# A change to a kernel

A Trainium2 kernel in raw Bass. Each change is traced through the code before it is run; then its result is given, and at the end why.

## The inputs

From the reference program:

~~~python
kernel_name = 'mk_audio_tower_d1_tok_audfeat512_r4_d92cd5'
~~~

The reference program's inputs, by name, type and shape:

~~~text
x: float32 [16, 750, 128]
L0_tok_W1: float32 [128, 512]
L0_tok_b1: float32 [512]
L0_tok_W2: float32 [512, 512]
L0_tok_b2: float32 [512]
L0_tok_W3: float32 [512, 1]
L0_tok_b3: float32 [1]
L0_attn_gamma: float32 [128]
L0_attn_beta: float32 [128]
L0_attn_wq1: float32 [512, 128]
L0_attn_wqd: float32 [512, 3]
L0_attn_wk1: float32 [512, 128]
L0_attn_wkd: float32 [512, 3]
L0_attn_wv1: float32 [512, 128]
L0_attn_wvd: float32 [512, 3]
L0_attn_wout: float32 [128, 512]
L0_ffn_gate_w: float32 [128, 16]
L0_ffn_w1: float32 [16, 128, 512]
L0_ffn_b1: float32 [16, 512]
L0_ffn_w2: float32 [16, 512, 128]
L0_ffn_b2: float32 [16, 128]
L0_ffn_sw1: float32 [128, 512]
L0_ffn_sb1: float32 [512]
L0_ffn_sw2: float32 [512, 128]
L0_ffn_sb2: float32 [128]
~~~

## The kernel

This version passes the check below. Parts that the changes do not touch are left out, as marked.

~~~python
import concourse.bass as bass
from concourse import mybir
from contextlib import ExitStack
F32 = mybir.dt.float32
F32R = mybir.dt.float32r
I32 = mybir.dt.int32
U32 = mybir.dt.uint32
BF16 = mybir.dt.bfloat16
ALU = mybir.AluOpType
ACT = mybir.ActivationFunctionType
AX_X = mybir.AxisListType.X
B, T, C = 16, 750, 128
N = T // 2
PT_ = 125
TT_, NT = T // PT_, N // PT_
D = 512
DC = D // 128
HEADS, DH = 8, 64
E = 16
TOK = B * N
CAP = TOK // E
NE = N + 1
# ... lines 23 to 28 stand in the diff
    if isinstance(value, int) and value <= 0:
        return
    eng.wait_ge(sem, value)
def wait_apart(eng, sem, value, passed):
    wait(eng, sem, value)
    if not isinstance(value, int):
        eng.sem_inc(passed, 1)
def cap(value, most):
    return min(value, most) if isinstance(value, int) else value
def valid(m):
    return not isinstance(m, int) or 0 <= m < B
def build(nc, x, tW1, tb1, tW2, tb2, tW3, tb3, gamma, beta, wq1, wqd, wk1, wkd, wv1, wvd, wout,
          gate_w, ew1, eb1, ew2, eb2, sw1, sb1, sw2, sb2, out):
    ctx = ExitStack()
    with ctx:
        ctx.enter_context(nc.allow_non_contiguous_dma(reason="short vectors, once"))
        def sb(name, shape, dt=F32):
            return ctx.enter_context(nc.sbuf_tensor(name, shape, dt))
        mid = ctx.enter_context(ExitStack())
        def sbm(name, shape, dt=F32):
            return mid.enter_context(nc.sbuf_tensor(name, shape, dt))
        def sem(name):
            return ctx.enter_context(nc.semaphore(name))
        z_dram = nc.dram_tensor("z_scratch", (2 * B, N), F32, kind="Internal").ap()
        table = nc.dram_tensor("token_table", (TOK, ROW), F32, kind="Internal").ap()
        table_b = table.rearrange("(b n) c -> b n c", n=N)
        bank = [ctx.enter_context(nc.psum_tensor(f"bank{i}", [128, 512], F32)) for i in range(8)]
        ident = sb("ident", [128, 128])
        gammac = sb("gammac", [128, 1])
        betac = sb("betac", [128, 1])
        sb1c = sb("sb1c", [128, DC])
        mhalf = sb("mhalf", [PT_, NT])
        probsT = sb("probsT", [128, 2 * N])
# ... lines 62 to 67 stand in the diff
        Hall = sb("Hall", [PT_, B, NT, C])
        sb2b = sb("sb2b", [PT_, C])
        SW2 = sb("SW2", [128, DC, 128])
        SW1 = sb("SW1", [128, D])
        qkd = sbm("qkd", [128, 2, DC, 3])
        vd = sbm("vd", [128, DC, 3])
        WQKT = sbm("WQKT", [128, 2, 2, D], F32R)
        WVT = sbm("WVT", [128, 2, D], F32R)
        WOT = sbm("WOT", [128, DC, 128])
        gate = sbm("gate", [128, E])
        nbias = sbm("nbias", [PT_, HEADS, N])
        grid0 = sbm("grid0", [PT_, N])
        grid1 = sbm("grid1", [PT_, N])
        csT = sbm("csT", [PT_, 2 * TT_, B])
        PASSES = ((0, 0), (0, 1), (1, 0))
        at = [0, DC * D, DC * D + 3 * D, DC * D + 4 * D]
        W2 = tTall[:, at[0]:at[1]].rearrange("p (k n) -> p k n", n=D)
        wraw = tTall[:, at[1]:at[2]].rearrange("p (n m d) -> p n m d", n=3, m=DC)
        woraw = tTall[:, at[2]:at[3]]
        out_rows = out.rearrange("b n c -> (b n) c")
        with ExitStack() as one:
            def sb_(name, shape, dt=F32):
                return one.enter_context(nc.sbuf_tensor(name, shape, dt))
            def sem(name):
                return one.enter_context(nc.semaphore(name))
            W1 = sb_("W1", [128, D])[:]
            W1hl = sb_("W1hl", [128, 2, D], F32R)
            W2hl = sb_("W2hl", [128, 2, DC, D], F32R)
            w3c = sb_("w3c", [128, DC])
            ones_k = sb_("ones_k", [128, 32])
            zacc = sb_("zacc", [128, 4, N])
            b1c = sb_("b1c", [128, DC])
            b2c = sb_("b2c", [128, DC])
            b3c = sb_("b3c", [B, 1])
            dist = sb_("dist", [PT_, N])
            zrow = sb_("zrow", [B, T])
            imp = sb_("imp", [B, T])
            isum = sb_("isum", [B, 2])
            ones_t = sb_("ones_t", [B, T])
            cs = sb_("cs", [B, T + 1])
            X = sb_("X", [PT_, 2, TT_, C])
# ... lines 109 to 113 left out
            diff = sb_("diff", [128, 128], I32)
# ... lines 115 to 122 left out
            s_sm = sem("s_same_expert_steps")
# ... lines 124 to 150 left out
            def _(sp):
# ... lines 152 to 156 left out
                sp.dma_start(b3c[:], tb3.rearrange("(o n) -> o n", o=1).broadcast_to([B, 1])).then_inc(s_w, 16)
                for n, w in enumerate((wq1, wk1, wv1)):
                    sp.dma_start(wraw[:, n], w.rearrange("(m p) d -> p m d", p=128)).then_inc(s_w2, 16)
                for n, w in enumerate((wqd, wkd)):
# ... lines 161 to 169 left out
                sp.dma_start(sb2b[:], sb2.rearrange("(o n) -> o n", o=1).broadcast_to([PT_, C])).then_inc(s_w2, 16)
# ... lines 171 to 190 left out
            def _(pool):
# ... lines 192 to 206 left out
                for h, slope in enumerate(slopes(HEADS)):
                    nc.gpsimd.tensor_scalar(nbias[:, h], dist[:], slope, None, ALU.mult).then_inc(s_pool, 1)
                    pool.wait_ge(s_pool, 9 + 2 * h)
                    nc.gpsimd.affine_select(out=nbias[:, h], in_=nbias[:, h], compare_op=ALU.is_ge, fill=MASKED,
                                            base=N - PT_, pattern=[[-1, N]], channel_multiplier=1).then_inc(s_pool, 1)
                nc.gpsimd.iota(diff[:], pattern=[[-1, 128]], base=128, channel_multiplier=1).then_inc(s_sm, 1)
                pool.wait_ge(s_sm, 3)
                nc.gpsimd.affine_select(out=before[:], in_=same[:], compare_op=ALU.is_gt, fill=0.0, base=0,
                                        pattern=[[1, 128]], channel_multiplier=-1).then_inc(s_bf, 1)
                pool.wait_ge(s_w2, 16 * OTHER_W)
                nc.gpsimd.tensor_scalar(qkd[:, 0], qkd[:, 0], -(DH ** -0.5), None, ALU.mult).then_inc(s_prep, 1)
            @block.tensor
            def _(pe):
                def layer1(g, p):
                    pe.wait_ge(s_xt, 2 * g + 2)
                    for m in range(DC):
                        wait(pe, s_g1, 4 * g + (m == DC - 1))
                        for n, (a, b) in enumerate(PASSES):
# ... lines 225 to 227 left out
                def layer2(g, p, ms):
                    pe.wait_ge(s_hs, 4 * g + 4)
                    for m in ms:
                        wait(pe, s_g2, 4 * g + m - 1)
                        for k in range(DC):
                            for n, (a, b) in enumerate(PASSES):
# ... lines 234 to 319 left out
            def _(dve):
# ... lines 321 to 347 left out
                    dve.wait_ge(s_setup, 4 + n)
                    nc.vector.tensor_tensor(W2hl[:, 1, :, half], W2[:, :, half], W2hl[:, 0, :, half],
                                            ALU.subtract).then_inc(s_ws, 1)
                dve.wait_ge(s_w2l, 16)
                split_w2(0)
                split_h(0, 0)
                dve.wait_ge(s_w, 16 * TOK_W)
                nc.vector.memset(ones_k[:], 1.0).then_inc(s_w3, 1)
                def weigh(g, s, i):
                    p = s % 2
                    for c in range(DC):
                        dve.wait_ge(s_g2, 4 * g + c + 1)
                        if c == 0:
                            wait(dve, s_z, i)
                            nc.vector.tensor_scalar(zacc[:, s], h2[:, p, 0], w3c[:, 0:1], None,
                                                    ALU.mult).then_inc(s_za, 1)
                        else:
                            dve.wait_ge(s_za, 4 * g + c)
                            nc.vector.scalar_tensor_tensor(out=zacc[:, s], in0=h2[:, p, c], scalar=w3c[:, c:c + 1],
                                                           in1=zacc[:, s], op0=ALU.mult, op1=ALU.add).then_inc(s_za, 1)
                def copy_z(i):
                    dve.wait_ge(s_z, i + 1)
                    wait(dve, s_zs, 16 * i)
                    nc.vector.tensor_copy(zsb[:], bank[6][:, :N]).then_inc(s_zc, 1)
                def two_batches(i):
                    for s in range(4):
                        g, p = 4 * i + s, s % 2
                        split_x(g + 1, 1 - p)
                        if isinstance(g, int) and g == 0:
                            split_w2(1)
                        if not isinstance(g, int) or g > 0:
                            weigh(g - 1, (s - 1) % 4, i if s else i - 1)
                        if s == 2 and not (isinstance(i, int) and i == 0):
                            copy_z(i - 1)
                        split_h(g + 1, 1 - p)
                two_batches(0)
                dve.wait_ge(s_sm, 1)
# ... lines 385 to 390 stand in the diff
                copy_z(B // 2 - 1)
                dve.wait_ge(s_sig, 1)
                nc.vector.tensor_scalar(imp[:], imp[:], TEMP, None, ALU.add).then_inc(s_zsum, 1)
                dve.wait_ge(s_zsum, 1)
                nc.vector.reduce_sum(isum[:, 0:1], imp[:], AX_X).then_inc(s_zsum, 1)
                dve.wait_ge(s_zsum, 2)
                nc.vector.reciprocal(isum[:, 1:2], isum[:, 0:1]).then_inc(s_zsum, 1)
                dve.wait_ge(s_zsum, 3)
                nc.vector.tensor_scalar(imp[:], imp[:], isum[:, 1:2], float(N), ALU.mult, ALU.mult).then_inc(s_zsum, 1)
                dve.wait_ge(s_zsum, 4)
                dve.wait_ge(s_pool, 8)
                nc.vector.tensor_tensor_scan(cs[:, 1:T + 1], ones_t[:], imp[:], 0.0, ALU.mult,
                                             ALU.add).then_inc(s_zsum, 1)
                dve.wait_ge(s_cp, 1)
                nc.vector.tensor_copy(csT[:].rearrange("p k b -> p (k b)"), bank[4][:PT_, :2 * TT_ * B])
        with ExitStack() as two:
            def sb_(name, shape, dt=F32):
                return two.enter_context(nc.sbuf_tensor(name, shape, dt))
            def sem(name):
                return two.enter_context(nc.semaphore(name))
            FIRST, LAST = -3, B + 1
            XPAD = N + 2
            XE = XPAD + 1
            SEG = (N, N + PT_, 0)
            LN = 7
            PW = 2 * N + 3
            TW = N + PT_
            X2 = sb_("X2", [PT_, 2, TT_, C])
            csb = sb_("csb", [PT_, 2 * TT_])
            cellmax = sb_("cellmax", [PT_, 2, N])
            overlap = sb_("overlap", [PT_, 2, N])
            Wt = sb_("Wt", [PT_, TT_, N])
            lnstat = sb_("lnstat", [PT_, NT, 6])
            lnmv = sb_("lnmv", [PT_, NT, 2])
            lnve = sb_("lnve", [PT_, NT])
            lnr = sb_("lnr", [PT_, NT])
            gstat = sb_("gstat", [PT_, NT, 6])
# ... lines 428 to 506 left out
            block = two.enter_context(nc.Block())
# ... lines 508 to 513 left out
            def _(sp):
                def body(b, u):
# ... lines 516 to 520 left out
                    if valid(m):
# ... lines 522 to 525 left out
                        sp.dma_start(probsT[m // 2 * E:(m // 2 + 1) * E, m % 2 * N:(m % 2 + 1) * N], pTs[:]
# ... lines 527 to 543 left out
            def _(pe):
# ... lines 545 to 556 left out
                def transpose_probs(b, c, q):
# ... lines 558 to 560 left out
                    for half, blocks in enumerate((((0, 0), (1, 0), (2, 0)), ((1, 1), (2, 1), (2, 2)))):
                        wait(pe, (s_pt0, s_pt1)[half], 2 * n + q)
                        for k, (i, j) in enumerate(blocks):
# ... lines 564 to 588 left out
                def project_qk(m, c, u):
                    pe.wait_ge(s_xt, m + 1)
                    for n, g in enumerate((G0, G1)):
# ... lines 592 to 599 left out
                        for n_, (a, x_) in enumerate(PASSES):
# ... lines 601 to 603 left out
                def project_v(m, c, u):
                    pe.wait_ge(s_qk, 8 * m + 2 * c + 1)
                    for n_, (a, x_) in enumerate(PASSES):
# ... lines 607 to 697 left out
                for n, (src, _) in enumerate(split_weights + [(woraw.rearrange("p (m d) -> p m d", m=DC), WOT)]):
# ... lines 699 to 703 left out
            def _(act):
                def exps(b, c, part):
                    n, r = 4 * b + c, c % 2
                    for k, (i, q) in enumerate(ORDER[part]):
                        w = (i + 1) * PT_
                        act.wait_ge(s_s, 6 * n + 2 * part + k + 1)
                        nc.scalar.activation(P[:, 2 * r + q, SEG[i]:SEG[i] + w], P[:, 2 * r + q, SEG[i]:SEG[i] + w],
                                             ACT.Exp, bias=nmax[:, 2 * r + q, i:i + 1], scale=-1.0,
                                             accum_out=psum_[:, r, i, q:q + 1]).then_inc(s_ex, 1)
                def copy_probs(b, c, q):
                    n, r = 4 * b + c, c % 2
                    wait(act, s_o, n - 1)
                    for half, w in enumerate((TW if q else N, TW)):
# ... lines 717 to 725 left out
                def body(b, u):
                    for h in range(HEADS):
# ... lines 728 to 777 left out
                        if isinstance(b, int) and (b, h) == (-2, 0):
                            for n, (_, dst) in enumerate(split_weights):
# ... lines 780 to 786 left out
            def _(pool):
# ... lines 788 to 792 left out
                def rsqrt(ve, r, mv, grow_, eps, s, n):
                    nc.gpsimd.tensor_scalar(ve[:], mv[:, :, 1], grow_, eps, ALU.mult, ALU.add).then_inc(s, 1)
                    pool.wait_ge(s, n + 1)
                    nc.gpsimd.tensor_tensor(r[:], ve[:], mhalf[:], ALU.pow).then_inc(s, 1)
                def ln_apply(dst, m, mv, r, s, n):
                    nc.gpsimd.tensor_tensor(dst[:, :, 0:C], Hall[:, m], mv[:, :, 0:1].broadcast_to([PT_, NT, C]),
                                            ALU.subtract).then_inc(s, 1)
                    pool.wait_ge(s, n + 3)
                    nc.gpsimd.tensor_tensor(dst[:, :, 0:C], dst[:, :, 0:C],
                                            r[:, :, None].broadcast_to([PT_, NT, C]), ALU.mult).then_inc(s, 1)
# ... lines 803 to 826 left out
            def _(dve):
# ... lines 828 to 833 left out
                def biased_max(b, c, part):
# ... lines 835 to 838 left out
                    for i, q in ORDER[part]:
                        w, at = (i + 1) * PT_, 0 if i else 2 * PT_
                        nc.vector.tensor_tensor_reduce(
                            out=P[:, 2 * r + q, SEG[i]:SEG[i] + w], in0=bS[q][:PT_, at:at + w],
                            in1=nbias[:, 2 * c + q, (2 - i) * PT_:N], scale=1.0, scalar=MASKED, op0=ALU.add,
                            op1=ALU.min, accum_out=nmax[:, 2 * r + q, i:i + 1]).then_inc(s_s, 1)
                def body(b, u):
                    for h in range(HEADS):
                        c, part = h // 2, h % 2
                        if isinstance(b, int) and (b, h) == (-2, 0):
                            for n, (_, dst) in enumerate(split_weights):
# ... lines 850 to 853 left out
                        if part == 1 and valid(m):
# ... lines 855 to 857 left out
                            nc.vector.tensor_tensor(OT[:, d].rearrange("p (t i) -> p t i", i=PT_),
                                                    bO[:, :N].rearrange("p (t i) -> p t i", i=PT_),
                                                    PT[:, d % 2, 1:4, N:TW], ALU.mult).then_inc(s_o, 1)
# ... lines 861 to 863 left out
                        if part == 1 and valid(m):
                            n = 4 * m + d
                            dve.wait_ge(s_vt0, n + 1)
                            nc.vector.scalar_tensor_tensor(out=tap1[:, 2], in0=G0[:, 1:N + 1], scalar=vd[:, d, 1:2],
                                                           in1=tap0[:, 2], op0=ALU.mult, op1=ALU.add
# ... lines 869 to 871 left out
                            nc.vector.scalar_tensor_tensor(out=VT[:], in0=G0[:, 2:N + 2], scalar=vd[:, d, 2:3],
                                                           in1=tap1[:, 2], op0=ALU.mult, op1=ALU.add
                                                           ).then_inc(s_vt, 1)
                        m, d = pair_before(b, c, 1)
                        if part == 0 and valid(m):
# ... lines 877 to 880 left out
                            nc.vector.tensor_copy(precw[:, d % 2], prec[:, d % 2, :, :, None].broadcast_to(
# ... lines 882 to 884 left out
                        if p in (0, 2, 4, 6) and valid(m):
                            for q in range(2):
# ... lines 887 to 889 left out
                                nc.vector.scalar_tensor_tensor(out=tap1[:, q], in0=ps[:, 1:N + 1],
                                                               scalar=qkd[:, q, d, 1:2], in1=tap0[:, q],
                                                               op0=ALU.mult, op1=ALU.add).then_inc(s_t1, 1)
                                dve.wait_ge(s_t1, n + 1)
                                wait(dve, s_sp, 8 * (m - 1) + 2 * d + 2)
                                nc.vector.scalar_tensor_tensor(out=QK[:, q, d], in0=ps[:, 2:N + 2],
                                                               scalar=qkd[:, q, d, 2:3], in1=tap1[:, q],
                                                               op0=ALU.mult, op1=ALU.add).then_inc(s_qk, 1)
                        if h == 0 and valid(b - 2):
                            m = b - 2
                            dve.wait_ge(s_le, m + 1)
                            nc.vector.reduce_sum(lsum[:], lg[:], AX_X).then_inc(s_lf, 1)
# ... lines 902 to 904 left out
                            nc.vector.tensor_tensor(row[:, :, C:ROW], lg[:],
                                                    lrec[:, :, None].broadcast_to([PT_, NT, E]),
                                                    ALU.mult).then_inc(s_lf, 1)
# ... lines 908 to 925 left out
                            nc.vector.tensor_tensor(xnThl[:, u, 1, 2:XPAD], xnT[:], xnThl[:, u, 0, 2:XPAD],
                                                    ALU.subtract).then_inc(s_xt, 1)
                        if h == 1 and valid(b - 2):
                            m = b - 2
                            dve.wait_ge(s_pp, m + 1)
                            wait(dve, s_ps, 16 * m)
                            nc.vector.tensor_copy(pTs[:], G1[:E, :N]).then_inc(s_pc, 1)
                        if h == 1 and valid(b + 3):
                            m = b + 3
                            wait(dve, s_wt, 6 * m)
                            nc.vector.tensor_copy(csb[:], csT[:, :, m]).then_inc(s_csb, 1)
                        if h == 3 and valid(b - 1):
                            m, base = b - 1, LN * (b - 1)
                            dve.wait_ge(s_wo, m + 1)
                            wait(dve, s_gp, 4 * m)
                            nc.vector.tensor_tensor(Hall[:, m], Hall[:, m],
                                                    G2[:PT_, :NT * C].rearrange("p (t c) -> p t c", c=C),
                                                    ALU.add).then_inc(s_g, 1)
                            wait_apart(dve, s_g, base + 1, s_on[0])
                            ln_stats(lambda t: Hall[:, m, t], gstat, gmv, s_g, base + 1)
                        if h == 7 and valid(b - 1):
                            m = b - 1
                            dve.wait_ge(s_lp, m + 1)
                            nc.vector.reduce_max(lmax[:], G1[:PT_, :NT * E].rearrange("p (t e) -> p t e", e=E),
                                                 AX_X).then_inc(s_lm, 1)
                            dve.wait_ge(s_lm, 2 * m + 1)
                            nc.vector.tensor_tensor(lg[:], G1[:PT_, :NT * E].rearrange("p (t e) -> p t e", e=E),
                                                    lmax[:, :, None].broadcast_to([PT_, NT, E]),
                                                    ALU.subtract).then_inc(s_lm, 1)
                bodies(dve, body)
        mid.close()
        EW1 = sb("EW1", [128, 2, D])
        EW2 = sb("EW2", [128, 2, DC, C])
        EB1 = sb("EB1", [128, 2, DC])
        EB2 = sb("EB2", [PT_, 2, C])
        with ExitStack() as three:
            def sb_(name, shape, dt=F32):
# ... lines 963 to 970 stand in the diff
            NSUB = 5
            SLOT = PT_ // NSUB
            NA = CAP // SLOT
            AW = 16
            COLS = TILES * PAIRS * E
            GE = 8
            NG = E // GE
            ROUND = 1.5 * 2.0 ** 23
            HALF = COLS // 2
            HOT_HALF = 3 + NA + SLOT
            HOT = 2 * HOT_HALF
            HOT_LISTS = HOT + NG + 1
# ... lines 983 to 994 stand in the diff
            ties = sb_("ties", [128, 2 * N])
            room = sb_("room", [128, 2])
            chosen = sb_("chosen", [128, 2 * N])
            place = sb_("place", [128, 2 * N])
            ones_r = sb_("ones_r", [128, 2 * N])
            quot = sb_("quot", [PT_, COLS])
            fa = sb_("fa", [PT_, COLS], BF16)
            fb = sb_("fb", [PT_, COLS], BF16)
            pidx = sb_("pidx", [PT_, 1])
            hotA = sb_("hotA", [PT_, COLS // GE, AW, GE], BF16)
            hotB = sb_("hotB", [PT_, SLOT, COLS], BF16)
            diagi = sb_("diagi", [128, GE], I32)
            diag = sb_("diag", [128, GE])
            picked = sb_("picked", [128, NG, SLOT, GE])
            lists = sb_("lists", [128, NG, SLOT])
            listT = sb_("listT", [SLOT, NG, AW, GE])
            spread = sb_("spread", [SLOT, 2 * PT_ - SLOT])
            slots = sb_("slots", [128, N])
            ends = sb_("ends", [128, TILES])
            passed = sb_("passed", [128, N])
            tile_of = sb_("tile_of", [128, E])
            ids = [[sb_(f"ids{r}_{k}", [PT_, 1], U32) for k in range(NT)] for r in range(RING)]
            tok = sb_("tok", [PT_, RING, NT, ROW])
            tokT = sb_("tokT", [128, 2, N])
            hE = sb_("hE", [128, 2, DC, N])
            score = sb_("score", [PT_, 2, NT])
            yE = sb_("yE", [PT_, 2, NT, C])
            CHOSEN_B, LIST_B, SMALL_B, IDX_B = (bank[0], bank[1]), (bank[3], bank[4]), bank[5], bank[1]
            SH_B, SY_B = (bank[6], bank[7]), bank[2]
            H_BANKS, TOK_B, Y_B = (0, 1, 3, 4), bank[5], (bank[2], bank[6])
            s_c = sem("s_pool_consts2")
            s_i = sem("s_dve_consts2")
            s_h = sem("s_shared_h_in_psum")
            s_hr = sem("s_shared_h_ready")
            s_y = sem("s_shared_y_in_psum")
            s_yc = sem("s_shared_y_copied")
            s_yr = sem("s_shared_sum_ready")
            s_out = [sem(f"s_shared_stored{u}") for u in range(RS)]
            s_hb = sem("s_shared_bias_added")
            s_n = sem("s_count_ready")
            s_tot = sem("s_total_in_psum")
            s_thr = sem("s_threshold_steps")
# ... lines 1037 to 1054 left out
            block = three.enter_context(nc.Block())
# ... lines 1056 to 1062 left out
            def load_expert(eng, e, u):
# ... lines 1064 to 1066 left out
                eng.dma_start(EB2[:, u], eb2[e].rearrange("(o n) -> o n", o=1).broadcast_to([PT_, C])
# ... lines 1068 to 1081 left out
            def _(pool):
# ... lines 1083 to 1094 left out
                def add_bias(b):
                    nc.gpsimd.tensor_tensor(Hall[:, b], Hall[:, b], sb2b[:, None, :].broadcast_to([PT_, NT, C]),
                                            ALU.add).then_inc(s_hb, 1)
                def add_shared(b):
                    pool.wait_ge(s_yc, b + 1)
                    pool.wait_ge(s_hb, b + 1)
                    nc.gpsimd.tensor_tensor(oS[:, b % RS], oS[:, b % RS], Hall[:, b], ALU.add).then_inc(s_yr, 1)
# ... lines 1102 to 1107 left out
                def scatter(e, r):
                    pool.wait_ge(s_ys, NT * (e + 1))
                    wait_apart(pool, s_sc, 16 * NT * e, s_on[1])
                    for k in range(NT):
                        nc.gpsimd.indirect_dma_start(
                            out=out_rows, out_offset=bass.IndirectOffsetOnAxis(ap=ids[r][k][:, 0:1], axis=0),
                            in_=yE[:, r % 2, k], in_offset=None, compute_op=ALU.add,
# ... lines 1115 to 1122 left out
                    add_shared(b)
                for b in range(B - RS, B):
                    pool.wait_ge(s_out[b % RS], 16 * (b // RS + 1))
                def turn(i):
                    for r in range(RING):
                        e = RING * i + r
                        scatter(e, r)
                        if exists(e + AHEAD):
                            gather(e + AHEAD, (r + AHEAD) % RING)
                turns(pool, turn)
                pool.wait_ge(s_sc, 16 * NT * E)
                for r in range(RING):
                    pool.wait_ge(s_ga[r], 16 * NT * (E // RING))
            @block.tensor
            def _(pe):
                def shared(n):
                    turn, q = n // 4, n % 4
                    if q < 2 and turn < B:
                        b = turn
                        for m in (2 * q, 2 * q + 1):
                            wait(pe, s_hr, 4 * b + m - 1)
                            nc.tensor.matmul(SH_B[m % 2][:, :N], SW1[:, m * 128:(m + 1) * 128],
                                             tTall[:, b * N:(b + 1) * N], start=True, stop=True).then_inc(s_h, 1)
                    if q >= 2 and turn > 0:
                        b = turn - 1
                        if q == 2:
                            pe.wait_ge(s_hr, 4 * b + 4)
                            wait(pe, s_yc, b)
                        for i in range(6 * (q - 2), 6 * (q - 1)):
                            t, k = i // DC, i % DC
                            last = nc.tensor.matmul(SY_B[:PT_, t * C:(t + 1) * C],
                                                    hS[:, b % 2, k, t * PT_:(t + 1) * PT_], SW2[:, k],
                                                    start=(k == 0), stop=(k == DC - 1))
                        if q == 3:
                            last.then_inc(s_y, 1)
                def shared_units(first, end):
                    for n in range(first, end):
# ... lines 1160 to 1167 stand in the diff
                pe.wait_ge(s_sel, 2)
                nc.tensor.matmul(SMALL_B[:, 2:3], same[:], cnt[:, 1:2], start=True, stop=True)
                nc.tensor.matmul(SMALL_B[:, 3:4], before[:], cnt[:, 2:3], start=True, stop=True).then_inc(s_m, 1)
                shared_units(done + 1, done + 4)
                pe.wait_ge(s_sel, 8)
                nc.tensor.matmul(SMALL_B[:, 4:5], before[:], place[:, 2 * N - 1:2 * N], start=True,
                                 stop=True).then_inc(s_m, 1)
                pe.wait_ge(s_sel, 9)
                for j in range(TILES):
                    last = nc.tensor.transpose(CHOSEN_B[j // 3][:PT_, (j % 3) * 128:(j % 3 + 1) * 128],
                                               chosen[:, j * PT_:(j + 1) * PT_], ident[:])
                last.then_inc(s_m, 1)
                shared_units(done + 4, done + 10)
                hotA2 = hotA[:].rearrange("p c a e -> p (c a e)")
                def collect(j, first, final):
                    for pair in range(PAIRS):
                        for g in range(NG):
                            c0 = j * PAIRS * E + pair * E + g * GE
                            last = nc.tensor.matmul(LIST_B[g][:, 0:SLOT * GE], hotA2[:, c0 * AW:(c0 + GE) * AW],
                                                    hotB[:, :, c0:c0 + GE], start=first and pair == 0,
                                                    stop=final and pair == PAIRS - 1)
                    return last
                pe.wait_ge(s_hot, HOT_HALF)
                pe.wait_ge(s_c, 3)
                for j in range(TILES // 2):
                    collect(j, j == 0, False)
                shared_units(done + 10, done + 13)
                pe.wait_ge(s_hot, HOT)
                for j in range(TILES // 2, TILES):
                    last = collect(j, False, j == TILES - 1)
                last.then_inc(s_m, 1)
                pe.wait_ge(s_hot, HOT_LISTS)
                for g in range(NG):
                    last = nc.tensor.transpose(SMALL_B[:SLOT, 8 + g * 128:8 + (g + 1) * 128], lists[:, g], ident[:])
# ... lines 1202 to 1208 stand in the diff
                    nc.tensor.matmul(IDX_B[:PT_, :NT * E], spread[:, at:at + PT_],
                                     listT[:, :, a:NA:NSUB].rearrange("b g k e -> b k g e"),
                                     start=(a == 0), stop=False)
                for k in range(NT):
                    last = nc.tensor.matmul(IDX_B[:PT_, k * E:(k + 1) * E], passed[:, k * PT_:(k + 1) * PT_],
                                            tile_of[:], start=False, stop=(k == NT - 1))
                last.then_inc(s_m, 1)
                shared_units(done + 13, UNITS)
                def transpose_tokens(e, r, turn):
                    pe.wait_ge(s_ga[r], 16 * NT * (turn + 1))
                    wait(pe, s_tc, e)
                    for k in range(NT):
                        last = nc.tensor.transpose(TOK_B[:, k * PT_:(k + 1) * PT_], tok[:, r, k, 0:C],
                                                   ident[:PT_, :PT_])
                    last.then_inc(s_tp, 1)
                def turn(i):
                    for r in range(RING):
                        e, u = RING * i + r, r % 2
                        pe.wait_ge(s_ew[u], 16 * 4 * (2 * i + r // 2 + 1))
                        pe.wait_ge(s_tc, e + 1)
                        for m in range(DC):
                            nc.tensor.matmul(bank[H_BANKS[m]][:, :N], EW1[:, u, m * 128:(m + 1) * 128], tokT[:, u],
                                             start=True, stop=True).then_inc(s_eh, 1)
                        if exists(e + 1):
                            transpose_tokens(e + 1, (r + 1) % RING, i + (r == RING - 1))
                        pe.wait_ge(s_ehr, 4 * e + 4)
                        wait(pe, s_yb, e - 1)
                        for t in range(NT):
                            for k in range(DC):
                                last = nc.tensor.matmul(Y_B[u][:PT_, t * C:(t + 1) * C],
                                                        hE[:, u, k, t * PT_:(t + 1) * PT_], EW2[:, u, k],
                                                        start=(k == 0), stop=(k == DC - 1))
                        last.then_inc(s_ey, 1)
                transpose_tokens(0, 0, 0)
                pe.wait_ge(s_idx, 1)
                pe.wait_ge(s_yc, B)
                turns(pe, turn)
            @block.scalar
            def _(act):
                def gelu_shared(b):
                    u = b % 2
                    for m in range(DC):
                        act.wait_ge(s_h, 4 * b + m + 1)
                        if m == 0:
                            wait(act, s_y, b - 1)
                        nc.scalar.activation(hS[:, u, m], SH_B[m % 2][:, :N], ACT.Gelu_apprx_tanh,
                                             bias=sb1c[:, m:m + 1]).then_inc(s_hr, 1)
                def copy_shared(b):
                    act.wait_ge(s_y, b + 1)
                    wait(act, s_out[b % RS], 16 * (b // RS))
                    nc.scalar.copy(oS[:, b % RS], SY_B[:PT_, :NT * C].rearrange("p (t c) -> p t c", c=C)
                                   ).then_inc(s_yc, 1)
                for b in range(B + 1):
                    if b < B:
                        gelu_shared(b)
                    if b > 0:
                        copy_shared(b - 1)
                def turn(i):
                    for r in range(RING):
                        e, u = RING * i + r, r % 2
                        for m in range(DC):
                            act.wait_ge(s_eh, 4 * e + m + 1)
                            nc.scalar.activation(hE[:, u, m], bank[H_BANKS[m]][:, :N], ACT.Gelu_apprx_tanh,
                                                 bias=EB1[:, u, m:m + 1]).then_inc(s_ehr, 1)
# ... lines 1273 to 1304 stand in the diff
                                        accum_out=cnt[:, 2:3]).then_inc(s_sel, 1)
                dve.wait_ge(s_sel, 2)
                dve.wait_ge(s_c, 1)
                nc.vector.tensor_tensor_scan(ties[:], ones_r[:], tied[:], 0.0, ALU.mult, ALU.add).then_inc(s_sel, 1)
                dve.wait_ge(s_m, 1)
                nc.vector.tensor_scalar(room[:, 0:1], SMALL_B[:, 2:3], -1.0, float(CAP), ALU.mult,
                                        ALU.add).then_inc(s_sel, 1)
                dve.wait_ge(s_sel, 4)
                nc.vector.tensor_tensor(room[:, 1:2], room[:, 0:1], SMALL_B[:, 3:4], ALU.subtract).then_inc(s_sel, 1)
                dve.wait_ge(s_sel, 5)
                nc.vector.scalar_tensor_tensor(out=ties[:], in0=ties[:], scalar=room[:, 1:2], in1=tied[:],
                                               op0=ALU.is_le, op1=ALU.mult).then_inc(s_sel, 1)
                dve.wait_ge(s_sel, 6)
                nc.vector.tensor_tensor(chosen[:], over[:], ties[:], ALU.add).then_inc(s_sel, 1)
                dve.wait_ge(s_sel, 7)
                nc.vector.tensor_tensor_scan(place[:], ones_r[:], chosen[:], 0.0, ALU.mult, ALU.add).then_inc(s_sel, 1)
                dve.wait_ge(s_sel, 8)
                dve.wait_ge(s_m, 2)
                nc.vector.scalar_tensor_tensor(out=chosen[:], in0=place[:], scalar=SMALL_B[:, 4:5], in1=chosen[:],
                                               op0=ALU.add, op1=ALU.mult).then_inc(s_sel, 1)
                nc.vector.tensor_scalar(ends[:], place[:, PT_ - 1::PT_], SMALL_B[:, 4:5], None,
                                        ALU.add).then_inc(s_end, 1)
                dve.wait_ge(s_m, 3)
                dve.wait_ge(s_c, 2)
                for n in range(2):
                    half = slice(n * HALF, (n + 1) * HALF)
                    nc.vector.tensor_scalar(quot[:, half], CHOSEN_B[n][:PT_, :HALF], 1.0 / SLOT,
                                            -(1.0 + SLOT // 2) / SLOT, ALU.mult, ALU.add).then_inc(s_hot, 1)
                    dve.wait_ge(s_hot, HOT_HALF * n + 1)
                    nc.vector.tensor_scalar(fa[:, half], quot[:, half], ROUND, -ROUND, ALU.add,
                                            ALU.add).then_inc(s_hot, 1)
                    dve.wait_ge(s_hot, HOT_HALF * n + 2)
                    nc.vector.scalar_tensor_tensor(out=fb[:, half], in0=fa[:, half], scalar=-float(SLOT),
                                                   in1=CHOSEN_B[n][:PT_, :HALF], op0=ALU.mult,
                                                   op1=ALU.add).then_inc(s_hot, 1)
                    for a in range(NA):
                        nc.vector.tensor_scalar(hotA[:, n * HALF // GE:(n + 1) * HALF // GE, a], fa[:, half].rearrange("p (c e) -> p c e", e=GE),
                                                float(a), pidx[:, 0:1], ALU.is_equal, ALU.mult).then_inc(s_hot, 1)
                    dve.wait_ge(s_hot, HOT_HALF * n + 3)
                    for b in range(SLOT):
                        nc.vector.tensor_scalar(hotB[:, b, half], fb[:, half], float(b + 1), None,
                                                ALU.is_equal).then_inc(s_hot, 1)
# ... lines 1347 to 1353 stand in the diff
                    if j == 0:
                        nc.vector.tensor_scalar(passed[:], slots[:], ends[:, 0:1], None, ALU.is_ge).then_inc(s_end, 1)
# ... lines 1356 to 1362 stand in the diff
                        "p (b e) -> p b e", e=GE), diag[:, None, :].broadcast_to([128, SLOT, GE]),
                        ALU.mult).then_inc(s_hot, 1)
                dve.wait_ge(s_hot, HOT_LISTS - 1)
                nc.vector.reduce_sum(lists[:].rearrange("p g b -> p (g b)"),
                                     picked[:].rearrange("p g b e -> p (g b) e"), AX_X).then_inc(s_hot, 1)
                dve.wait_ge(s_m, 5)
                nc.vector.tensor_copy(listT[:].rearrange("b g a e -> b (g a e)"), SMALL_B[:SLOT, 8:8 + E * AW]
                                      ).then_inc(s_hot, 1)
                dve.wait_ge(s_m, 6)
                nc.vector.tensor_copy(idx[:].rearrange("p e k -> p k e"), IDX_B[:PT_, :NT * E].rearrange(
                    "p (k e) -> p k e", e=E)).then_inc(s_idx, 1)
                def take_ids(e, r):
                    for k in range(NT):
                        last = nc.vector.tensor_copy(ids[r][k][:], idx[:, e, k:k + 1])
                    last.then_inc(s_id, 1)
                def take_tokens(e, r):
                    dve.wait_ge(s_tp, e + 1)
                    nc.vector.tensor_copy(tokT[:, r % 2], TOK_B[:, :N]).then_inc(s_tc, 1)
                    wait(dve, s_ys, NT * (e - 1))
                    nc.vector.tensor_copy(score[:, r % 2], tok[:, r, :, bass.ds(C + e, 1)].rearrange(
                        "p k o -> p (k o)")).then_inc(s_scr, 1)
                def turn(i):
                    for r in range(RING):
                        e, u = RING * i + r, r % 2
                        if exists(e + 1):
                            take_tokens(e + 1, (r + 1) % RING)
                        dve.wait_ge(s_ey, e + 1)
                        dve.wait_ge(s_scr, e + 1)
                        wait(dve, s_sc, 16 * NT * (e - 1))
                        nc.vector.tensor_tensor(yE[:, u], Y_B[u][:PT_, :NT * C].rearrange(
                            "p (t c) -> p t c", c=C), EB2[:, u, None, :].broadcast_to([PT_, NT, C]),
                            ALU.add).then_inc(s_yb, 1)
                        dve.wait_ge(s_yb, e + 1)
                        for k in range(NT):
                            nc.vector.tensor_scalar(yE[:, u, k], yE[:, u, k], score[:, u, k:k + 1], None,
                                                    ALU.mult).then_inc(s_ys, 1)
                        if exists(e + AHEAD):
                            wait(dve, s_sc, 16 * NT * e)
# ... lines 1401 to 1411 left out
def kernel(**inputs):
# ... lines 1413 to 1422 left out
    for i, (shape, dtype) in enumerate(_OUTS):
# ... lines 1424 to 1429 left out
~~~

## The check

Each version is built for the chip and then run in the instruction-level simulator with its race detector on. The run must end, and the outputs must be finite and agree with the reference within bounds. A version can fail by a data race, a semaphore race, a deadlock, NaN or inf, wrong values, a read of memory that it has not written, or a refusal by the build. The simulator fills memory that was never written with NaN and refuses most reads of bytes that still belong to an earlier tile.

## Change 1, to the kernel above

~~~diff
--- before.py
+++ after.py
@@ -23,6 +23,7 @@
 ROW = C + E
 TEMP, EPS = 1e-5, 1e-5
 MASKED = 3.4028234663852886e38
+BITS = 30
 def slopes(heads):
     return [2.0 ** (-8.0 * (h + 1) / heads) for h in range(heads)]
 def wait(eng, sem, value):
@@ -62,6 +63,7 @@
         idx = sb("idx", [PT_, E, NT], U32)
         thr = sb("thr", [128, 1], I32)
         cnt = sb("cnt", [128, 4])
+        tries = sb("tries", [128, BITS // 2, 3], I32)
         same = sb("same", [128, 128])
         before = sb("before", [128, 128])
         tTall = sb("tTall", [128, TOK])
@@ -385,6 +387,9 @@
                 nc.vector.tensor_scalar(diff[:], diff[:], E - 1, None, ALU.bitwise_and).then_inc(s_sm, 1)
                 dve.wait_ge(s_sm, 2)
                 nc.vector.tensor_scalar(same[:], diff[:], 0.0, None, ALU.is_equal).then_inc(s_sm, 1)
+                for n in range(BITS // 2):
+                    for k in range(3):
+                        nc.vector.memset(tries[:, n, k:k + 1], (k + 1) << (BITS - 2 - 2 * n)).then_inc(s_sm, 1)
                 with dve.Fori(1, B // 2) as i:
                     two_batches(i)
                 weigh(2 * B - 1, 3, B // 2 - 1)
@@ -963,8 +968,7 @@
                 return three.enter_context(nc.sbuf_tensor(name, shape, dt))
             def sem(name):
                 return three.enter_context(nc.semaphore(name))
-            TOPBIT = 29
-            STEPS = TOPBIT + 1
+            STEPS = BITS // 2
             RS = 3
             TILES = T // PT_
             PAIRS = B // 2
@@ -983,12 +987,12 @@
             AHEAD = 3
             RING = 4
             UNITS = 4 * (B + 1)
-            STEP_UNITS = [(k + 1) * 46 // STEPS for k in range(STEPS)]
+            STEP_UNITS = [(k + 1) * 45 // STEPS for k in range(STEPS)]
             SHARED_BEFORE = 13
             hS = sb_("hS", [128, 2, DC, N])
             oS = sb_("oS", [PT_, RS, NT, C])
-            step = sb_("step", [128, 2], I32)
-            cand = sb_("cand", [128, 1], I32)
+            reached = sb_("reached", [128, 3])
+            cand = sb_("cand", [128, 3], I32)
             grow = sb_("grow", [128, 1], I32)
             over = sb_("over", [128, 2 * N])
             tied = sb_("tied", [128, 2 * N])
@@ -1160,8 +1164,8 @@
                         shared(n)
                 done = 0
                 for k in range(STEPS):
-                    pe.wait_ge(s_n, k + 1)
-                    nc.tensor.matmul(SMALL_B[:, 0:1], same[:], cnt[:, 0:1], start=True, stop=True).then_inc(s_tot, 1)
+                    pe.wait_ge(s_n, 3 * k + 3)
+                    nc.tensor.matmul(SMALL_B[:, 8:11], same[:], cnt[:, 0:3], start=True, stop=True).then_inc(s_tot, 1)
                     shared_units(done, STEP_UNITS[k])
                     done = STEP_UNITS[k]
                 shared_units(done, done + 1)
@@ -1202,7 +1206,7 @@
                 last.then_inc(s_m, 1)
                 pe.wait_ge(s_hot, HOT_LISTS + 1)
                 pe.wait_ge(s_c, 7)
-                pe.wait_ge(s_i, 3)
+                pe.wait_ge(s_i, 4)
                 pe.wait_ge(s_end, TILES + 1)
                 for a in range(NSUB):
                     at = PT_ - SLOT - a * SLOT
@@ -1273,32 +1277,32 @@
                 turns(act, turn)
             @block.vector
             def _(dve):
-                def count(n):
-                    nc.vector.tensor_scalar(over[:], probsT[:], cand[:, 0:1].bitcast(F32), 0.0, ALU.is_ge, ALU.add,
-                                            accum_out=cnt[:, 0:1]).then_inc(s_n, 1)
-                def decide(n, k):
+                def count():
+                    for k, flags in enumerate((over, tied, ties)):
+                        nc.vector.tensor_scalar(flags[:], probsT[:], cand[:, k:k + 1].bitcast(F32), 0.0, ALU.is_ge,
+                                                ALU.add, accum_out=cnt[:, k:k + 1]).then_inc(s_n, 1)
+                def decide(n):
                     dve.wait_ge(s_tot, n + 1)
-                    nc.vector.scalar_tensor_tensor(out=grow[:], in0=SMALL_B[:, 0:1], scalar=float(CAP),
-                                                   in1=step[:, k:k + 1], op0=ALU.is_ge, op1=ALU.mult).then_inc(s_thr, 1)
+                    nc.vector.tensor_scalar(reached[:], SMALL_B[:, 8:11], float(CAP), float(1 << (BITS - 2 - 2 * n)),
+                                            ALU.is_ge, ALU.mult).then_inc(s_thr, 1)
                     dve.wait_ge(s_thr, 4 * n + 1)
-                    nc.vector.scalar_tensor_tensor(out=cand[:], in0=grow[:], scalar=thr[:, 0:1],
-                                                   in1=step[:, 1 - k:2 - k], op0=ALU.bitwise_or,
-                                                   op1=ALU.bitwise_or).then_inc(s_thr, 1)
+                    with nc.allow_low_precision(reason="a sum of three equal powers of two or zeros, exact"):
+                        nc.vector.reduce_sum(grow[:], reached[:], AX_X).then_inc(s_thr, 1)
+                    dve.wait_ge(s_thr, 4 * n + 2)
                     if n < STEPS - 1:
-                        dve.wait_ge(s_thr, 4 * n + 2)
-                        count(n + 1)
+                        nc.vector.scalar_tensor_tensor(out=cand[:], in0=tries[:, n + 1], scalar=thr[:, 0:1],
+                                                       in1=grow[:, 0:1].broadcast_to([128, 3]), op0=ALU.bitwise_or,
+                                                       op1=ALU.bitwise_or).then_inc(s_thr, 1)
+                        dve.wait_ge(s_thr, 4 * n + 3)
+                        count()
                     nc.vector.tensor_tensor(thr[:], thr[:], grow[:], ALU.bitwise_or).then_inc(s_thr, 1)
-                    nc.vector.tensor_scalar(step[:, k:k + 1], step[:, 1 - k:2 - k], 1, None,
-                                            ALU.logical_shift_right).then_inc(s_thr, 1)
-                    dve.wait_ge(s_thr, 4 * n + 4)
+                    dve.wait_ge(s_thr, 4 * n + (4 if n < STEPS - 1 else 3))
                 nc.vector.memset(thr[:], 0).then_inc(s_i, 1)
-                nc.vector.memset(cand[:], 1 << TOPBIT).then_inc(s_i, 1)
-                nc.vector.memset(step[:, 0:1], 1 << TOPBIT).then_inc(s_i, 1)
-                nc.vector.memset(step[:, 1:2], 1 << (TOPBIT - 1)).then_inc(s_i, 1)
-                dve.wait_ge(s_i, 4)
-                count(0)
+                nc.vector.tensor_copy(cand[:], tries[:, 0]).then_inc(s_i, 1)
+                dve.wait_ge(s_i, 2)
+                count()
                 for n in range(STEPS):
-                    decide(n, n % 2)
+                    decide(n)
                 nc.vector.tensor_scalar(over[:], probsT[:], thr[:, 0:1].bitcast(F32), 0.0, ALU.is_gt, ALU.add,
                                         accum_out=cnt[:, 1:2]).then_inc(s_sel, 1)
                 nc.vector.tensor_scalar(tied[:], probsT[:], thr[:, 0:1].bitcast(F32), 0.0, ALU.is_equal, ALU.add,
@@ -1347,7 +1351,7 @@
                 dve.wait_ge(s_c, 5)
                 nc.vector.tensor_scalar(diagi[:], diagi[:], GE - 1, None, ALU.bitwise_and).then_inc(s_i, 1)
                 nc.vector.tensor_scalar(tile_of[:], same[:, 0:E], float(PT_), None, ALU.mult).then_inc(s_i, 1)
-                dve.wait_ge(s_i, 5)
+                dve.wait_ge(s_i, 3)
                 nc.vector.tensor_scalar(diag[:], diagi[:], 0.0, None, ALU.is_equal).then_inc(s_i, 1)
                 for j in range(TILES):
                     dve.wait_ge(s_end, j + 1)
@@ -1356,7 +1360,7 @@
                     else:
                         nc.vector.scalar_tensor_tensor(out=passed[:], in0=slots[:], scalar=ends[:, j:j + 1],
                                                        in1=passed[:], op0=ALU.is_ge, op1=ALU.add).then_inc(s_end, 1)
-                dve.wait_ge(s_i, 7)
+                dve.wait_ge(s_i, 5)
                 dve.wait_ge(s_m, 4)
                 for g in range(NG):
                     nc.vector.tensor_tensor(picked[:, g], LIST_B[g][:, :SLOT * GE].rearrange(
~~~

### Trace

**Step 1: the hunks, in order.**
1. `BITS = 30` is a module constant.
2. `tries` is a new outer SBUF tile, [128, 15, 3] I32, 180 bytes per partition.
3. In the first phase DVE adds 45 `memset`s into `tries`, each incrementing `s_sm`.
4. `TOPBIT` goes and `STEPS` falls from 30 to 15.
5. `STEP_UNITS` ends at 45 instead of 46. `step` goes, `reached` [128, 3] F32 comes, and `cand` grows to [128, 3].
6. On PE, the wait on `s_n` becomes 3k+3, and the matmul takes `cnt[:, 0:3]` into `SMALL_B[:, 8:11]` (bank 5).
7. The PE wait on `s_i` goes from 3 to 4.
8. `count` and `decide` are rewritten, and the `s_i` set-up shrinks from four increments to two.
9. The DVE waits on `s_i` go from 5 to 3 and from 7 to 5.

**Step 2: `s_sm`.** Pool waits for 3 before reading `same`. The increments are the `iota` (1), the `bitwise_and` after `dve.wait_ge(s_sm, 1)` (2), `same` after the wait for 2 (3), then the memsets, 4 to 48. Could a memset stand in for `same` and release Pool early? The memsets follow `same` on one DVE queue, which the Trainium skill's PSUM page calls strict FIFO. The values 1 and 2 are also gated, so the third increment is that of `same`. No printed wait names a value above 3, so the extra 45 satisfy nothing by accident.

**Step 3: the contents of `tries`.** The value is `(k + 1) << (28 - 2n)`. For n=0 this gives 1, 2 and 3 times 2^28; for n=7, the same times 2^14; for n=14, 1, 2 and 3. All have two significant bits, are exact in fp32, and lie below 2^31. The loops write all 45 words. The first read is `tensor_copy(cand[:], tries[:, 0])` in the third block, two block ends later. The tile belongs to the outer `ctx`, so closing `one` or `mid` does not free it. Its growth is 180 bytes; the totals of the first two phases cannot be formed from the printed lines.

**Step 4: set-up and the first count.** `memset(thr)` brings `s_i` to 1 and the copy into `cand` to 2; `dve.wait_ge(s_i, 2)` covers both before `count()`. The three tensor_scalars read `probsT` and one column each of `cand`, bitcast to F32, and write `over`, `tied` and `ties`, all [128, 2N]. Their accumulators go to `cnt` columns 0, 1 and 2. Outputs are disjoint, so none needs a wait on its neighbour. Is `ties` declared? It is, lower in the same allocation list and before the block.

**Step 5: the PE side.** For k=0 PE waits `s_n` ≥ 3, for k=7 ≥ 24, for k=14 ≥ 45. DVE calls `count()` once at start and in `decide(0)` to `decide(13)`, 15 calls times 3, so 45. The next count is issued only after `decide` has waited `s_tot`, so 3k+3 names exactly the third increment of call k. The matmul contracts 128 partitions, giving [128, 3] in one bank; `start=True` clears flags over bank 5, where no accumulation is open. DVE reads only columns 8 to 10, which were written. Could the next matmul overwrite them during that read? It needs the next count, which follows `wait_ge(s_thr, 4n+1)`. The later transposes into `SMALL_B[:SLOT, 8...]` come after `HOT_LISTS`, far behind.

**Step 6: `decide`, by numbers.**
- n=0: `reached` brings `s_thr` to 1, and the wait for 1 precedes `reduce_sum` into `grow` (2). The wait for 2 precedes `cand` (3), the wait for 3 precedes `count()`, and `thr |= grow` makes 4, which is awaited.
- n=7: the base is 28, and values run 29 to 32.
- n=14: the base is 56. `reached` is 57, `grow` 58, no `cand`, `thr` 59; the wait is 4·14+3 = 59.

Rewriting `cand` while the former count reads it is closed by `wait_ge(s_tot, n + 1)`, which needs the three `s_n` increments. The write of `thr` follows the completed read of `thr` by `cand` through the wait for 4n+3. Rewriting `over`, `tied`, `ties` and `cnt` is likewise behind `s_tot`.

**Step 7: arithmetic.** Counts fall as the candidate rises, and nonnegative floats order as their bits do. If 0, 1, 2 or 3 candidates reach 375, the sum is that number times 2^(28−2n), precisely the two bits wanted. Three times 2^28 is exact in fp32 and fits `grow` I32. The next candidate is `tries[n+1] | thr | grow` with disjoint bits. The largest is 0x3FFFFFFF, a finite float just below 2. The final `thr` equals that of a 30-bit bitwise search.

**Step 8: operand legality.** `reached` takes one PSUM input and fp32 immediates. `reduce_sum` has fp32 in and I32 out inside `allow_low_precision`; it is not an accumulator read, so the skill's int32 refusal for those is not met. The scalar_tensor_tensor has I32 throughout, with [128, 3] inputs and `grow` broadcast from [128, 1], all starting in partition 0, so the quadrant hazard does not arise. Bitwise mode passes pointer scalars raw.

**Step 9: `s_i`.** The count is now thr 1, cand 2, diagi 3, tile_of 4, diag 5. DVE waits 3 before reading `diagi` and 5 before `diag` in `picked`. PE waits 4 before reading `tile_of`. All three match. Other waits on `s_i` in left-out lines cannot be checked.

**Step 10: the units.** `STEP_UNITS[k]` is 3(k+1): 3, 24 at k=7, 45 at k=14. Then 45, 46–48, 49–54, 55–57 and 58–67 are issued, contiguous to `UNITS` 68. Can one unit fewer starve something? Batch 12's sum ends at unit 4·13+3 = 55, which is still issued before `pe.wait_ge(s_c, 7)`, so `SHARED_BEFORE = 13` remains reachable there. At `pe.wait_ge(s_c, 3)`, however, units now reach 54, where they reached 55. This would hang only if Pool's third constant came after `add_shared(12)`; Pool's order is left out. Activation needs `s_h` for batch 13 (units 52, 53), already issued.

**Step 11: after the search.** The final `over` and `tied` writes replace `cnt` columns 1 and 2. PE's last read of them is closed by `decide(14)`'s wait on `s_tot` 15. The scan into `ties` follows `wait_ge(s_sel, 2)`, so the scratch use leaves nothing behind.

**Step 12: weighing.** No fault was found on the printed lines. The riskiest new access is DVE refilling `cand` and `cnt` for the next count, closed by `dve.wait_ge(s_tot, n + 1)` together with `pe.wait_ge(s_n, 3 * k + 3)`. The remaining doubts are Pool's unseen constant order and the builder's view of an I32 reduction. The forecast is a pass.

Verdict before the run: it passes the check (chance of passing: 87 in 100).

### Result

The version passed the check.

## Why change 1 passed

A near version failed with a data race:

~~~text
RaceCondition: Single-core race (core 0)
WRITE(over) without proper synchronization with prior op WRITE(over) which is DVE instruction #2194, but this WRITE is only synchronized with DVE instructions through #2193.
Prior Instruction I-14274 : DVE TensorScalarPtr wait:S[s_dve_consts2]>=2 out=[dt.float32@over_set:[[750, 128], [1, 750]], dt.float32@cnt_set:[[4, 128], [1, 1]]] in=[dt.float32@probsT_set:[[750, 128], [1, 750]], dt.float32@cand_set:[[3, 128], [1, 1]], 0] op0=AluOpType.is_ge reverse0=False op1=AluOpType.add reverse1=False apply_transpose=False is_tensor_scalar_addr=False is_scalar_tensor_tensor=False is_tensor_tensor_scan=False negate_second_output=False  update:S[s_count_ready]++1
[cut]
~~~

From that version to this one:

~~~diff
--- before.py
+++ after.py
@@ -1279,6 +1279,6 @@
             def _(dve):
                 def count():
-                    for k in range(3):
-                        nc.vector.tensor_scalar(over[:], probsT[:], cand[:, k:k + 1].bitcast(F32), 0.0, ALU.is_ge,
+                    for k, flags in enumerate((over, tied, ties)):
+                        nc.vector.tensor_scalar(flags[:], probsT[:], cand[:, k:k + 1].bitcast(F32), 0.0, ALU.is_ge,
                                                 ALU.add, accum_out=cnt[:, k:k + 1]).then_inc(s_n, 1)
                 def decide(n):
~~~

The place most easily broken is `count()`: three `tensor_scalar` instructions issued back to back on DVE with no wait between them, each with a full [128, 2N] flag output as well as its accumulator column. The passing version writes `for k, flags in enumerate((over, tied, ties))`, so the three flag outputs are separate tiles, and the accumulators go to disjoint columns `cnt[:, k:k + 1]` of one tile.

The near version wrote `over[:]` in all three. The message reports exactly that pair: a `WRITE(over)` against a prior `WRITE(over)`, DVE instruction #2194, with the later write synchronized only through #2193. The prior instruction waits on `s_dve_consts2` ≥ 2 and increments `s_count_ready`, so it belongs to the first `count()`. The rule, from the message, is that two DVE writes to the same bytes need a wait or an explicit drain between them even on one queue. The VectorE page agrees in part: its DRAIN is not a data-visibility fence. It measures read-after-write.

Between calls, reuse of the three tiles is ordered by `dve.wait_ge(s_tot, n + 1)`: PE increments `s_tot` only after `pe.wait_ge(s_n, 3 * k + 3)`, hence after all three counts.

On a chip. No chip run of this version is shown, and a pass in the simulator leaves that open.

The trace in hindsight. Step 4 decided it: "Outputs are disjoint, so none needs a wait on its neighbour", with step 6 closing reuse across calls through `s_tot`. Step 10's "they reached 55" holds as well: before the change `done` was 46 after the loop and `shared_units(done + 4, done + 10)` ended at 56, so units 0 to 55 were issued; 55 names the last unit, and 54 likewise is now the last. Step 9 (other `s_i` waits) and step 10 (Pool's order of `s_c`) rested on left-out lines. The pass settles both for the simulator, and also the doubt about an I32 `reduce_sum`, which the build accepted.

To carry over. When one DVE pass becomes several issued without waits, check that every output of each, including flag outputs kept only as scratch beside an accumulator, has its own bytes, and that a wait orders the next round's reuse.
